# A change to a kernel

A Trainium2 kernel in Tile for eight cores. Each change is traced through the code before it is run; then its result is given, and at the end why.

## The inputs

From the reference program:

~~~python
kernel_name = 'mk_vit_tower_postln_d1_tok_img1024_r4_1adfb1'
~~~

The reference program's inputs, by name, type and shape, before any split over the cores:

~~~text
x: bfloat16 [64, 3, 96, 96]
L0_tok_ln1_g: bfloat16 [768]
L0_tok_ln1_b: bfloat16 [768]
L0_tok_W_proj: bfloat16 [768, 256]
L0_tok_b_proj: bfloat16 [256]
L0_tok_ln2_g: bfloat16 [256]
L0_tok_ln2_b: bfloat16 [256]
L0_tok_cls_token: bfloat16 [1, 1, 256]
L0_tok_pos_emb: bfloat16 [1, 37, 256]
L0_attn_Wq: bfloat16 [256, 256]
L0_attn_bq: bfloat16 [256]
L0_attn_Wk: bfloat16 [256, 256]
L0_attn_bk: bfloat16 [256]
L0_attn_Wv: bfloat16 [256, 256]
L0_attn_bv: bfloat16 [256]
L0_attn_Wo: bfloat16 [256, 256]
L0_attn_bo: bfloat16 [256]
L0_ffn_W_qkv: bfloat16 [256, 768]
L0_ffn_b_qkv: bfloat16 [768]
L0_ffn_W_gate: bfloat16 [256, 8]
L0_ffn_b_gate: bfloat16 [8]
L0_ffn_W_experts: bfloat16 [8, 256, 256]
L0_ffn_b_experts: bfloat16 [8, 256]
~~~

## The kernel

This version passes the check below.

~~~python
import numpy as np
import ml_dtypes
import concourse.bass as bass
import concourse.tile as tile
from concourse import mybir
BF = mybir.dt.bfloat16
F32 = mybir.dt.float32
ALU = mybir.AluOpType
ACT = mybir.ActivationFunctionType
AX = mybir.AxisListType
NWARM = 6
LAG = 5.0
def input_shard_spec():
    return {"x": (("core_a", "core_b", "hbm"), None, None, None)}
def _consts():
    c = np.zeros((128, 128 + 5 * 74 + 2), np.float32)
    for p in range(128):
        c[p, 498 + (p // 16) % 2] = 1.0
    c[:, :128] = np.eye(128)
    for u, base in enumerate((0, 64)):
        for j in range(37):
            c[base + j, 128 + (2 * u) * 74 + j] = 1.0
            c[base + j, 128 + (2 * u + 1) * 74 + 37 + j] = 1.0
    for j in range(74):
        c[j % 37, 128 + 4 * 74 + j] = 1.0
        c[37 + (j % 37 == 0), 128 + 4 * 74 + j] = 1.0
    return c.astype(ml_dtypes.bfloat16)
def kernel(tc, ins, outs):
    nc = tc.nc
    out = outs[0]
    V, S, P, T, Y = nc.vector, nc.scalar, nc.gpsimd, nc.tensor, nc.sync
    cst_d = nc.inline_tensor(_consts(), "cst_tab")
    from contextlib import ExitStack
    es = ExitStack()
    with es:
        W = es.enter_context(tc.sbuf_pool(name="wts", bufs=1))
        wk = es.enter_context(tc.sbuf_pool(name="work", bufs=2))
        ps = es.enter_context(tc.psum_pool(name="ps", bufs=4))
        def bank(q):
            return ps.tile([128, 512], F32, name=f"ps{q}", tag=f"ps{q}", bufs=(3, 3, 1)[q])
        X3 = W.tile([72, 2, 1536], BF, name="X3")
        Wr = W.tile([128, 2, 3, 256], BF, name="Wr")
        g1 = W.tile([128, 6], BF, name="g1")
        b1 = W.tile([128, 6], BF, name="b1")
        cst = W.tile([128, 128 + 372], BF, name="cst")
        x = ins["x"]
        ones = W.tile([128, 128], BF, name="ones")
        V.memset(ones[:], 1.0)
        warm = W.tile([128, 512], BF, name="warm")
        V.memset(warm[:], 0.0)
        wb = bank(1)
        for _ in range(NWARM):
            T.matmul(wb[:], ones[:], warm[:], start=True, stop=True)
        GB = W.tile([128, 6, 96], BF, name="GB")
        V.memset(GB[:], 0.0)
        xv = x[:, :, :, :].rearrange("(q b) c (h ph) w -> q (b c h) (ph w)", q=2, ph=16)
        Y.dma_start(out=X3[:, 0, :], in_=xv[0])
        S.dma_start(out=cst[:], in_=cst_d[:, :])
        S.dma_start(out=Wr[:].rearrange("p f c e -> p f (c e)"),
                    in_=ins["L0_tok_W_proj"][:, :].rearrange("(f p c) e -> p f (c e)", f=2, c=3))
        S.preload_act_table_set("natural_log_exp_and_others")
        Y.dma_start(out=g1[:].rearrange("p (f c) -> p f c", f=2),
                    in_=ins["L0_tok_ln1_g"][:].rearrange("(f p c) -> p f c", f=2, c=3), allow_slow_non_contiguous=True)
        Y.dma_start(out=X3[:, 1, :], in_=xv[1])
        Y.dma_start(out=b1[:].rearrange("p (f c) -> p f c", f=2),
                    in_=ins["L0_tok_ln1_b"][:].rearrange("(f p c) -> p f c", f=2, c=3), allow_slow_non_contiguous=True)
        ident = cst[:, 0:128]
        sel = [cst[:, 128 + 74 * i:128 + 74 * (i + 1)] for i in range(4)]
        araw = []
        for n in ("Wq", "Wk", "Wv", "Wo"):
            t = W.tile([128, 2, 256], BF, name="raw" + n)
            Y.dma_start(out=t[:], in_=ins["L0_attn_" + n][:, :].rearrange("(o p) i -> p o i", p=128))
            araw.append(t)
        ROWS = W.tile([128, 4, 256], BF, name="ROWS")
        V.memset(ROWS[:], 0.0)
        bprow, bqrow, bq2row, borow = [ROWS[:, i, :] for i in range(4)]
        bgrow = W.tile([128, 8], BF, name="bgrow")
        V.memset(bgrow[:], 0.0)
        BE = W.tile([128, 256], BF, name="BE")
        V.memset(BE[:], 0.0)
        GPr = W.tile([39, 512], BF, name="GPr")
        V.memset(GPr[:], 0.0)
        P.dma_start(out=bprow[0:1], in_=ins["L0_tok_b_proj"][:].unsqueeze(0))
        P.dma_start(out=GPr[37:38, 0:256], in_=ins["L0_tok_ln2_g"][:].unsqueeze(0))
        P.dma_start(out=GPr[0:37, 256:512], in_=ins["L0_tok_pos_emb"][0])
        P.dma_start(out=GPr[37:38, 256:512], in_=ins["L0_tok_ln2_b"][:].unsqueeze(0))
        P.dma_start(out=GPr[38:39, 256:512], in_=ins["L0_tok_cls_token"][0])
        Y.dma_start(out=bqrow[0:1], in_=ins["L0_attn_bq"][:].unsqueeze(0))
        Y.dma_start(out=borow[0:1], in_=ins["L0_attn_bo"][:].unsqueeze(0))
        bvc = W.tile([128, 2], BF, name="bvc")
        Y.dma_start(out=bvc[:], in_=ins["L0_attn_bv"][:].rearrange("(o p) -> p o", p=128), allow_slow_non_contiguous=True)
        Wf = W.tile([128, 2, 768], BF, name="Wf")
        Y.dma_start(out=Wf[:], in_=ins["L0_ffn_W_qkv"][:, :].rearrange("(o p) i -> p o i", p=128))
        Y.dma_start(out=bq2row[0:1], in_=ins["L0_ffn_b_qkv"][0:256].unsqueeze(0))
        Wg = W.tile([128, 2, 8], BF, name="Wg")
        Y.dma_start(out=Wg[:], in_=ins["L0_ffn_W_gate"][:, :].rearrange("(o p) i -> p o i", p=128), allow_slow_non_contiguous=True)
        Y.dma_start(out=bgrow[0:1], in_=ins["L0_ffn_b_gate"][:].unsqueeze(0))
        Y.dma_start(out=BE[0:8, :], in_=ins["L0_ffn_b_experts"][:, :])
        Y.dma_start(out=BE[8:9, :], in_=ins["L0_ffn_b_qkv"][512:768].unsqueeze(0))
        We = W.tile([128, 8, 2, 256], BF, name="We")
        for e in range(0, 8, 2):
            Y.dma_start(out=We[:, e:e + 2].rearrange("p e o f -> p (e o) f"),
                        in_=ins["L0_ffn_W_experts"][e:e + 2].rearrange("e (o p) f -> p (e o) f", p=128))
        XT = [W.tile([128, 6, 2, 74], BF, name=f"XT{q}") for q in range(2)]
        for q in range(2):
            V.memset(XT[q][:, :, :, 0:74:37], 0.0)
        eps5 = W.tile([128, 1], F32, name="eps5")
        V.memset(eps5[:], 1e-5)
        R = W.tile([96, 4, 74], BF, name="R")
        P.memset(R[64:96], 1.0)
        e32 = W.tile([96, 96], BF, name="e32")
        P.memset(e32[:], 0.0)
        P.memset(e32[0:1, 32:33], 1.0)
        e32c = W.tile([96, 1], BF, name="e32c")
        P.memset(e32c[:], 0.0)
        P.memset(e32c[32:33, :], 1.0)
        g1f = W.tile([128, 6], F32, name="g1f")
        mask = W.tile([128, 2], F32, name="mask")
        P.tensor_copy(mask[:], cst[:, 498:500])
        Wr6 = Wr[:].rearrange("p f c e -> p (f c) e")
        vps, epsvs = [None, None], [None, None]
        Wp = W.tile([128, 6, 256], BF, name="Wp")
        CB = W.tile([96, 256], BF, name="CB")
        Xw = [W.tile([72, 6, 256], BF, name=f"Xw{q}") for q in range(2)]
        SQ = [W.tile([128, 6, 148], BF, name=f"sq{q}") for q in range(2)]
        XF = [t[:].rearrange("p j u t -> p j (u t)") for t in XT]
        def x_windows(q):
            V.tensor_copy(Xw[q][:].rearrange("p w (a r) -> p w a r", a=16), X3[:, q, :].rearrange("p (a w r) -> p w a r", a=16, w=6))
        def x_transpose(q):
            tiles = []
            for f in range(2):
                t = bank(q)
                tb = t[:, 0:216].bitcast(BF)
                for w in range(6):
                    T.transpose(tb[:, w * 72:(w + 1) * 72], Xw[q][:, w, f * 128:(f + 1) * 128], ident[0:72, 0:72])
                tiles.append(tb)
            return tiles
        def x_evac(q, tiles):
            for f in range(2):
                src_ = tiles[f].rearrange("p (w b c h) -> p c b h w", w=6, b=4, c=3)
                dst_ = XT[q][:, 3 * f:3 * f + 3].rearrange("p c u (b t) -> p c (u b) t", b=2)[:, :, :, 1:37].rearrange("p c b (h w) -> p c b h w", w=6)
                (V.tensor_copy, S.copy)[f](dst_, src_)
            xa, sa = XF[q], SQ[q]
            V.tensor_tensor(sa[:, 0:3], xa[:, 0:3], xa[:, 0:3], op=ALU.mult)
            S.square(sa[:, 3:6], xa[:, 3:6])
        def x_sums(q):
            sp = bank(q)
            for k in range(2):
                for j in range(6):
                    T.matmul(sp[0:64, k * 148:(k + 1) * 148], ones[:, 0:64], (XF[q], SQ[q])[k][:, j, :],
                             start=(j == 0), stop=(j == 5))
            return sp
        def x_stats(q, sp):
            Rq = R[:, 2 * q:2 * q + 2, :].rearrange("p a b -> p (a b)")
            m2 = wk.tile([64, 148], F32, name="m2")
            S.activation(m2[:], sp[0:64, 0:148], ACT.Square, scale=1.0 / 768)
            V.tensor_scalar(Rq[0:32], sp[0:32, 0:148], 1.0 / 768, None, op0=ALU.mult)
            var = wk.tile([64, 148], F32, name="var")
            V.scalar_tensor_tensor(var[:], sp[0:64, 148:296], 1.0 / 768, m2[:], op0=ALU.mult, op1=ALU.subtract)
            lnv = wk.tile([64, 148], F32, name="lnv")
            S.activation(lnv[32:64], var[32:64], ACT.Ln, bias=eps5[32:64])
            S.activation(Rq[32:64], lnv[32:64], ACT.Exp, scale=0.5)
        def x_proj(q):
            vps[q] = [bank(q)[0:74, 0:256] for _ in range(2)]
            for pr in range(2):
                for j in range(6):
                    T.matmul(vps[q][pr], XT[q][:, j, pr, :], Wp[:, j, :], start=(j == 0), stop=False)
        def x_bias(q):
            for pr in range(2):
                T.matmul(vps[q][pr], R[:, 2 * q + pr, :], CB[:], start=False, stop=True)
            stp = bank(q)
            for u in range(2):
                T.matmul(stp[0:74, u:u + 1], R[:, 2 * q + u, :], e32c[:], start=True, stop=True)
            epsv = wk.tile([74, 2], F32, name="epsv")
            S.activation(epsv[:], stp[0:74, 0:2], ACT.Square, scale=float(np.sqrt(1e-5)))
            epsvs[q] = epsv
        WqT = W.tile([128, 2, 256], BF, name="WqT")
        WkT = W.tile([128, 2, 256], BF, name="WkT")
        WvT = W.tile([128, 2, 256], BF, name="WvT")
        WoT = W.tile([128, 2, 256], BF, name="WoT")
        GP = W.tile([74, 512], BF, name="GP")
        G2, PB = GP[:, 0:256], GP[:, 256:512]
        boB = W.tile([74, 256], BF, name="boB")
        bvb = W.tile([128, 2, 74], BF, name="bvb")
        P.tensor_copy(bvb[:], bvc[:].unsqueeze(2).broadcast_to([128, 2, 74]))
        ones2 = W.tile([128, 148], BF, name="ones2")
        P.memset(ones2[:], 1.0)
        def prep_w(wi, q):
            pt = bank(q)
            ptb = pt[:, 0:256].bitcast(BF).rearrange("p (i o) -> p i o", i=2)
            for it in range(2):
                for o in range(2):
                    T.transpose(ptb[:, it, o * 128:(o + 1) * 128], araw[wi][:, o, it * 128:(it + 1) * 128], ident)
            S.copy([WqT, WkT, WvT, WoT][wi][:], ptb)
        def prep_gp(q):
            gp = bank(q)
            T.matmul(gp[0:74, :], cst[0:39, 424:498], GPr[:], start=True, stop=True)
            S.copy(GP[:], gp[0:74, :])
        def prep_bo(q):
            pb = bank(q)
            for it in range(2):
                T.matmul(pb[0:74, 0:256], bvb[:, it, :], WoT[:, it, :], start=(it == 0), stop=False)
            T.matmul(pb[0:74, 0:256], ones[:, 0:74], borow[:], start=False, stop=True)
            S.copy(boB[:], pb[0:74, 0:256])
        ET = mybir.EngineType
        class LN:
            def __init__(self, dst, src, eps):
                self.dst, self.src, self.eps = dst, src, eps
            def stats(self):
                st = wk.tile([74, 2, 6], F32, name="st", bufs=4)
                self.mv = wk.tile([74, 2, 2], F32, name="mv", bufs=4)
                for u in range(2):
                    V.bn_stats(st[:, u], self.src[u])
                for u in range(2):
                    V.bn_aggr(self.mv[:, u], st[:, u])
            def rstd(self):
                mv = self.mv
                l = wk.tile([74, 2], F32, name="l", bufs=4)
                self.rs = rs = wk.tile([74, 2], F32, name="rs", bufs=4)
                if self.eps is None:
                    S.activation(l[:], mv[:, :, 1], ACT.Ln, bias=eps5[0:74])
                else:
                    V.tensor_tensor(l[:], mv[:, :, 1], self.eps, op=ALU.add)
                    S.activation(l[:], l[:], ACT.Ln)
                S.activation(rs[:], l[:], ACT.Exp, scale=-0.5)
            def apply(self):
                rs, mv = self.rs, self.mv
                nm = wk.tile([74, 1], F32, name="nmr", bufs=4)
                V.scalar_tensor_tensor(nm[:], mv[:, 1, 0:1], -1.0, rs[:, 1:2], op0=ALU.mult, op1=ALU.mult)
                V.tensor_scalar(self.dst[0], self.src[0], mv[:, 0, 0:1], rs[:, 0:1], op0=ALU.subtract, op1=ALU.mult)
                S.activation(self.dst[1], self.src[1], ACT.Identity, scale=rs[:, 1:2], bias=nm[:])
        def transpose_to(dst, src, q):
            t = bank(q)
            tb = t[:, 0:148].bitcast(BF).rearrange("p (u f q) -> p u f q", u=2, f=2)
            for u in range(2):
                for ft in range(2):
                    T.transpose(tb[:, u, ft, :], src[:, u, ft * 128:(ft + 1) * 128], ident[0:74, 0:74])
            S.copy(dst, tb)
        h_tm = W.tile([74, 4, 256], BF, name="h_tm")
        hres = W.tile([74, 4, 256], BF, name="hres")
        hT = W.tile([128, 4, 2, 74], BF, name="hT")
        h2 = W.tile([74, 4, 256], BF, name="h2")
        h2T = W.tile([128, 4, 2, 74], BF, name="h2T")
        fin = [W.tile([74, 256 + 8 * (i == 3)], BF, name=f"fin{i}") for i in range(4)]
        P.memset(fin[3][:, 256:264], 0.0)
        RZ = [W.tile([128, 2, 2, 16], F32, name=f"RZ{q}") for q in range(2)]
        PAD = 32
        half1 = W.tile([128, 101], BF, name="half1")
        P.memset(half1[:], 0.0)
        P.memset(half1[0:37, 0:64], 1.0)
        P.memset(half1[64:101, 64:101], 1.0)
        def order(later, earlier):
            tc.add_manual_dep(later.ins, earlier.ins.name, mybir.DependencyInfo(mybir.DependencyClass.NoSync, mybir.DependencyReason.DATA), reason="psum bank")
        class Attn:
            def __init__(self, li, xT, wq, wk_, wv, bq):
                self.li, self.xT, self.wq, self.wk, self.wv, self.bq = li, xT, wq, wk_, wv, bq
                self.V = W.tile([128, 4, 16, 17], BF, name=f"V{li}")
                P.memset(self.V[:, :, :, 16:17], 1.0)
                self.Pt = []
                for q in range(2):
                    t = W.tile([128, 1184 + PAD], BF, name=f"Pt{li}{q}")
                    P.memset(t[:, 1184:], 1.0)
                    self.Pt.append(t)
                self.QK = [W.tile([128, 6, 2, 74], BF, name=f"QK{li}{q}") for q in range(2)]
                self.A = [[W.tile([128, 256], BF, name=f"A{li}{q}{a}") for a in range(2)] for q in range(2)]
                self.sb, self.bk = [None, None], [None, None]
            def qk(self, q):
                xq, QK = self.xT[:, 2 * q:2 * q + 2], self.QK[q]
                t = bank(q)
                for ft in range(2):
                    for it in range(2):
                        T.matmul(t[:, ft * 148:(ft + 1) * 148].rearrange("p (u c) -> p u c", u=2), self.wk[:, it, ft * 128:(ft + 1) * 128],
                                 xq[:, :, it, :], start=(it == 0), stop=(it == 1))
                S.copy(QK[:, 2:6:3].rearrange("p s u c -> p s (u c)"), t[:, 0:296].rearrange("p (s c) -> p s c", s=2))
                tq = []
                for ft in range(2):
                    o_ = bank(q)[:, 0:148]
                    tq.append(o_)
                    T.matmul(o_, self.bq[:, ft * 128:(ft + 1) * 128], ones2[:], start=True, stop=False)
                    for it in range(2):
                        T.matmul(o_.rearrange("p (u c) -> p u c", u=2), self.wq[:, it, ft * 128:(ft + 1) * 128], xq[:, :, it, :], start=False, stop=(it == 1))
                for ft, par in ((0, 0), (1, 1), (1, 0), (0, 1)):
                    o_ = QK[:, 3 * ft + par].rearrange("p u c -> p (u c)")
                    if par == 0:
                        V.tensor_scalar(o_, tq[ft], mask[:, 0:1], None, op0=ALU.mult)
                    else:
                        S.mul(o_, tq[ft], mask[:, 1:2])
            def v(self, q):
                xq = self.xT[:, 2 * q:2 * q + 2]
                t = bank(2)
                for u in range(2):
                    for it in range(2):
                        T.matmul(t[0:64, u * 256:(u + 1) * 256], xq[:, u, it, 0:64], self.wv[:, it, :], start=(it == 0), stop=(it == 1))
                    for it in range(2):
                        T.matmul(t[64:101, u * 256:(u + 1) * 256], xq[:, u, it, 37:74], self.wv[:, it, :], start=(it == 0), stop=(it == 1))
                V.tensor_copy(self.V[0:101, 2 * q:2 * q + 2, :, 0:16], t[0:101].rearrange("p (u h d) -> p u h d", u=2, h=16))
            @staticmethod
            def place(i, u, ft):
                return (i, (u * 2 + ft) * 74) if i < 3 else (ft, 296 + u * 74)
            def score(self, q, i, u, ft, D):
                sb, QK, last = self.sb[q], self.QK[q], D is None
                r = slice(32 * i, 32 * i + 32)
                b_, o_ = self.place(i, u, ft)
                c = slice(o_, o_ + 74)
                d = slice((u * 2 + ft) * 74, (u * 2 + ft) * 74 + 74)
                mm = []
                mm.append(T.matmul(sb[b_][0:64, c], QK[r, 3 * ft + 2, u, 0:64],
                                   QK[r, 3 * ft:3 * ft + 2, u, 0:37], start=True, stop=last, tile_position=(32 * i, 0)))
                if not last:
                    mm.append(T.matmul(sb[b_][0:64, c], half1[:, 0:64], D[i][:, d], start=False, stop=True, tile_position=(0, 0)))
                mm.append(T.matmul(sb[b_][64:101, c], QK[r, 3 * ft + 2, u, 37:74],
                                   QK[r, 3 * ft:3 * ft + 2, u, 37:74], start=True, stop=last, tile_position=(32 * i, 64)))
                if not last:
                    mm.append(T.matmul(sb[b_][64:101, c], half1[:, 64:101], D[i][:, d], start=False, stop=True, tile_position=(0, 64)))
                return mm
            def scores(self, q, D=None):
                sb = self.sb[q] = [bank(q) for _ in range(3)]
                first = []
                for ft in range(2):
                    for u in range(2):
                        for i in range(3):
                            first += self.score(q, i, u, ft, D)
                for p_ in first[:-1]:
                    order(first[-1], p_)
                seen = wk.tile([128, 1], F32, name="seen")
                rd = V.tensor_copy(seen[64:65], sb[2][64:65, 295:296])
                for ft in range(2):
                    for u in range(2):
                        for s_ in self.score(q, 3, u, ft, D):
                            tc.add_manual_dep(s_.ins, rd.ins.name, mybir.DependencyInfo(mybir.DependencyClass.Sync, mybir.DependencyReason.DATA), reason="psum bank")
            def exps(self, q):
                for b_ in (2, 0, 1):
                    n = 444 if b_ < 2 else 296
                    S.activation(self.Pt[q][0:101, b_ * 444:b_ * 444 + n], self.sb[q][b_][0:101, 0:n], ACT.Exp, scale=0.25)
            def row_max(self, q):
                QK, D = self.QK[q], []
                idq = wk.tile([128, 37], BF, name="idq", bufs=1)
                V.tensor_tensor(idq[:], ident[:, 0:37], ident[:, 64:101], op=ALU.add)
                for i in range(4):
                    r = slice(32 * i, 32 * i + 32)
                    t = bank(q)
                    for g in range(8):
                        u, ft, par = g // 4, (g // 2) % 2, g % 2
                        T.matmul(t[0:64, g * 37:(g + 1) * 37], QK[r, 3 * ft + par, u, 0:64],
                                 QK[r, 3 * ft + 2, u, 0:37], start=True, stop=True, tile_position=(32 * i, 0))
                        T.matmul(t[64:101, g * 37:(g + 1) * 37], QK[r, 3 * ft + par, u, 37:74],
                                 QK[r, 3 * ft + 2, u, 37:74], start=True, stop=True, tile_position=(32 * i, 64))
                    mx = wk.tile([128, 8], F32, name="mx")
                    V.tensor_reduce(mx[0:101], t[0:101, 0:296].rearrange("p (g k) -> p g k", g=8), axis=AX.X, op=ALU.max)
                    V.tensor_scalar(mx[0:101], mx[0:101], -1.0, None, op0=ALU.mult)
                    d = wk.tile([128, 296], BF, name=f"D{i}", bufs=1)
                    P.memset(d[:], 0.0)
                    V.tensor_tensor(d[0:101].rearrange("p (g k) -> p g k", g=8), mx[0:101].unsqueeze(2).broadcast_to([101, 8, 37]),
                                    idq[0:101].unsqueeze(1).broadcast_to([101, 8, 37]), op=ALU.mult)
                    D.append(d)
                return D
            def pv(self, q):
                Pt = self.Pt[q]
                bk = self.bk[q] = [bank(q), bank(q)]
                for i in range(4):
                    for ft in range(2):
                        for par in range(2):
                            h = 8 * ft + 2 * i + par
                            for ab in range(2):
                                for u in range(2):
                                    kb, M = 64 * ab, (64, 37)[u]
                                    b_, o_ = self.place(i, u, ft)
                                    off = b_ * 444 + o_ + par * 37
                                    T.matmul(bk[ab][64 * u:64 * u + M, h * 17:h * 17 + 17], Pt[kb:kb + 37, off:off + M],
                                             self.V[kb:kb + 37, 2 * q + u, h, :], start=True, stop=True, tile_position=(kb, 64 * u))
            def norm(self, q):
                for ab in range(2):
                    ov = self.bk[q][ab][:, 0:272].rearrange("p (h d) -> p h d", h=16)
                    rz = RZ[q][0:101, self.li, ab]
                    V.reciprocal(rz, ov[0:101, :, 16])
                    V.tensor_tensor(self.A[q][ab][0:101, :].rearrange("p (h d) -> p h d", h=16), ov[0:101, :, 0:16],
                                    rz.unsqueeze(2).broadcast_to([101, 16, 16]), op=ALU.mult)
        at1 = Attn(0, hT, WqT, WkT, WvT, bqrow)
        at2 = Attn(1, h2T, Wf[:, :, 0:256], Wf[:, :, 256:512], Wf[:, :, 512:768], bq2row)
        Cs = [W.tile([74, 2, 128], BF, name=f"C{q}") for q in range(2)]
        for q in range(2):
            P.memset(Cs[q][:], 0.0)
            P.memset(Cs[q][:, :, 8:9], 1.0)
        class Stream:
            def __init__(self, q):
                self.q = q
                self.sl = slice(2 * q, 2 * q + 2)
                self.aT = W.tile([128, 2, 2, 74], BF, name=f"aT{q}")
                self.zn = W.tile([74, 2, 256], BF, name=f"zn{q}")
                self.xs = W.tile([128, 8, 2, 148], BF, name=f"xs{q}")
                self.Cb = W.tile([128, 9, 148], BF, name=f"Cb{q}")
            def e_stats(self):
                self.ln = LN([self.zn[:, 0], self.zn[:, 1]], vps[self.q], epsvs[self.q][:])
                self.ln.stats()
            def ln_rstd(self):
                self.ln.rstd()
            def ln_apply(self):
                self.ln.apply()
            def e_h(self):
                zn, hq = self.zn, h_tm[:, self.sl, :]
                V.tensor_tensor(zn[:], zn[:], G2.unsqueeze(1).broadcast_to([74, 2, 256]), op=ALU.mult)
                V.tensor_tensor(hq, zn[:], PB.unsqueeze(1).broadcast_to([74, 2, 256]), op=ALU.add)
            def e_res(self):
                hq = h_tm[:, self.sl, :]
                P.tensor_tensor(hres[:, self.sl, :], hq, boB[:].unsqueeze(1).broadcast_to([74, 2, 256]), op=ALU.add)
            def e_T(self):
                transpose_to(hT[:, self.sl], h_tm[:, self.sl, :], self.q)
            def sel_T(self):
                q, A = self.q, at1.A[self.q]
                t = bank(q)
                tv = t[:, 0:296].rearrange("p (u f q) -> p u f q", u=2, f=2)
                for u in range(2):
                    for ft in range(2):
                        for ab in range(2):
                            T.matmul(tv[:, u, ft, :], A[ab][0:101, ft * 128:(ft + 1) * 128], sel[2 * u + ab][0:101], start=(ab == 0), stop=(ab == 1))
                S.copy(self.aT[:], tv)
            def res(self):
                self.r_ = [bank(self.q)[0:74, 0:256] for _ in range(2)]
                for u in range(2):
                    T.matmul(self.r_[u], ident[0:74, 0:74], hres[:, 2 * self.q + u, :], start=True, stop=False)
            def wo(self):
                for u in range(2):
                    for it in range(2):
                        T.matmul(self.r_[u], self.aT[:, u, it, :], WoT[:, it, :], start=False, stop=(it == 1))
                self.ln = LN([h2[:, 2 * self.q + u, :] for u in range(2)], self.r_, None)
            def ln_stats(self):
                self.ln.stats()
            def h2_T(self):
                transpose_to(h2T[:, self.sl], h2[:, self.sl, :], self.q)
            def g_logits(self):
                q = self.q
                lg = bank(2)
                self.lv = lg[0:74, 0:16].rearrange("p (u e) -> p u e", u=2)
                for u in range(2):
                    for it in range(2):
                        T.matmul(self.lv[:, u], h2T[:, 2 * q + u, it, :], Wg[:, it, :], start=(it == 0), stop=False)
                    T.matmul(self.lv[:, u], ones[:, 0:74], bgrow[:], start=False, stop=True)
            def g_soft(self):
                lv = self.lv
                m8 = wk.tile([74, 2, 8], F32, name="m8")
                nm = wk.tile([74, 2], F32, name="nm")
                ex = wk.tile([74, 2, 8], F32, name="ex")
                sm = wk.tile([74, 2], F32, name="sm")
                em = wk.tile([74, 2, 8], F32, name="em")
                for u in range(2):
                    V.max(m8[:, u], lv[:, u])
                V.tensor_scalar(nm[:], m8[:, :, 0], -1.0, None, op0=ALU.mult)
                for u in range(2):
                    S.activation(ex[:, u], lv[:, u], ACT.Exp, bias=nm[:, u:u + 1], accum_out=sm[:, u:u + 1])
                self.m8, self.ex, self.sm, self.em = m8, ex, sm, em
            def g_comb(self):
                lv, m8, ex, sm, em = self.lv, self.m8, self.ex, self.sm, self.em
                V.reciprocal(sm[:], sm[:])
                for u in range(2):
                    V.scalar_tensor_tensor(em[:, u], lv[:, u], m8[:, u, 1:2], ex[:, u], op0=ALU.is_ge, op1=ALU.mult)
                for u in range(2):
                    V.tensor_scalar(Cs[self.q][:, u, 0:8], em[:, u], sm[:, u:u + 1], None, op0=ALU.mult)
            def g_bcast(self, half):
                C, e0, n = Cs[self.q], 4 * half, 4 + half
                cbp = bank(2)[:, 0:n * 74].bitcast(BF)
                for k in range(n):
                    for u in range(2):
                        e = e0 + k
                        w_ = C[:, u, e:e + 1].broadcast_to([74, 128]) if e < 8 else C[:, u]
                        T.transpose(cbp[:, (2 * k + u) * 74:(2 * k + u + 1) * 74], w_, ident[0:74, 0:74])
                S.copy(self.Cb[:, e0:e0 + n], cbp.rearrange("p (e c) -> p e c", c=148))
            def g_xs(self, half):
                es = slice(4 * half, 4 * half + 4)
                for ft in range(2):
                    V.tensor_tensor(self.xs[:, es, ft].rearrange("p e (u t) -> p e u t", u=2), self.Cb[:, es].rearrange("p e (u t) -> p e u t", u=2),
                                    h2T[:, self.sl, ft].unsqueeze(1).broadcast_to([128, 4, 2, 74]), op=ALU.mult)
            def check(self):
                q = self.q
                rz = RZ[q][0:101].rearrange("p l a h -> p (l a h)")
                big = wk.tile([128, 64], F32, name="big")
                bad = wk.tile([128, 64], BF, name="bad")
                P.tensor_scalar(big[0:101], rz, 1e-30, 1e30, op0=ALU.is_lt, op1=ALU.mult)
                P.tensor_tensor(bad[0:101], big[0:101], rz, op=ALU.add)
                t = bank(q)
                T.matmul(t[0:74, 0:64], ones[0:101, 0:74], bad[0:101], start=True, stop=True)
                m = wk.tile([74, 8], F32, name="m")
                V.max(m[:], t[0:74, 0:64])
                V.tensor_scalar(fin[3][:, 256 + q:257 + q], m[:, 0:1], 1e20, None, op0=ALU.is_ge)
            def again(self):
                self.safe(at1)
                self.res()
                self.sel_T()
                self.wo()
                self.ln_stats()
                self.ln_rstd()
                self.ln_apply()
                self.h2_T()
                self.safe(at2)
                self.g_logits()
                self.g_soft()
                self.g_comb()
                for u in range(2):
                    self.g_bcast(u)
                    self.g_xs(u)
                self.moe(0)
                self.moe(1)
                self.moe_sum()
                self.o_T()
                self.ln_stats()
                self.ln_rstd()
                self.ln_apply()
            def safe(self, a):
                q = self.q
                a.qk(q)
                a.v(q)
                D = a.row_max(q)
                a.scores(q, D)
                a.exps(q)
                a.pv(q)
                a.norm(q)
            def moe(self, half):
                q = self.q
                if half == 0:
                    self.fm = bank(q)
                fm = self.fm
                if half == 1:
                    for ft in range(2):
                        fs = slice(ft * 128, (ft + 1) * 128)
                        T.matmul(fm[:, ft * 148:(ft + 1) * 148], BE[:, fs], self.Cb[:, 8, :], start=False, stop=False)
                for e in range(4 * half, 4 * half + 4):
                    for it in range(2):
                        for ft in range(2):
                            fs = slice(ft * 128, (ft + 1) * 128)
                            T.matmul(fm[:, ft * 148:(ft + 1) * 148], We[:, e, it, fs], self.xs[:, e, it, :], start=(e + it + ft == 0), stop=False)
            def moe_sum(self):
                q, fm = self.q, self.fm
                self.xo = wk.tile([128, 2, 2, 74], BF, name="xo")
                for u in range(2):
                    for ft in range(2):
                        fs = slice(ft * 128, (ft + 1) * 128)
                        for ab in range(2):
                            T.matmul(fm[:, (ft * 2 + u) * 74:(ft * 2 + u + 1) * 74], at2.A[q][ab][0:101, fs], sel[2 * u + ab][0:101],
                                     start=False, stop=(u + ft + ab == 3))
                V.tensor_tensor(self.xo[:], fm[:, 0:296].rearrange("p (f u t) -> p f u t", f=2, u=2), h2T[:, self.sl].rearrange("p u f t -> p f u t"), op=ALU.add)
            def o_T(self):
                rb = [bank(self.q)[0:74, 0:128].bitcast(BF) for _ in range(2)]
                for u in range(2):
                    for ft in range(2):
                        T.transpose(rb[u][:, ft * 128:(ft + 1) * 128], self.xo[:, ft, u, :], ident)
                self.ln = LN([fin[2 * self.q + u][:, 0:256] for u in range(2)], rb, None)
        every = [W.tile([74, 8, 256 + 8 * (i == 3)], BF, name=f"every{i}") for i in range(4)]
        ov = out[:, :, :].rearrange("(r a two) t e -> a (two t) r e", r=8, two=2)
        def gather(q):
            mine = range(2 * q, 2 * q + 2)
            with tc.collective(replica_groups=[list(range(8))], shared_outs=[every[i][:] for i in mine], sems=2) as cc:
                inc = [cc.remote_dma_broadcast_einops(every[i][:], fin[i][:], remote_sem=cc.sems[i % 2], repeat="R p f -> S p R f") for i in mine]
                for i in mine:
                    cc.wait_inc(cc.sems[i % 2], inc[i % 2], acquire=[every[i][:]])
            for i in mine:
                (Y, (Y, S)[q])[i % 2].dma_start(out=ov[i], in_=every[i][:, :, 0:256])
        st = [Stream(q) for q in range(2)]
        def steps(q, t):
            s = st[q]
            L = []
            def add(dt, fn, *a):
                L.append((t + dt, q, fn, a))
            add(0.0, s.e_stats)
            add(1.0, s.ln_rstd)
            add(1.7, s.ln_apply)
            add(2.4, s.e_h)
            add(3.2, s.e_T)
            for a, b in ((at1, 4.1), (at2, 14.4)):
                add(b, a.qk, q)
                add(b + 0.7, a.v, q)
                add(b + 1.5, a.scores, q)
                add(b + 2.4, a.exps, q)
                add(b + 3.0, a.pv, q)
                add(b + 4.4, a.norm, q)
            add(5.5, s.e_res)
            add(8.4, s.res)
            add(9.5, s.sel_T)
            add(10.4, s.wo)
            add(11.2, s.ln_stats)
            add(12.2, s.ln_rstd)
            add(12.9, s.ln_apply)
            add(13.5, s.h2_T)
            add(14.5, s.g_logits)
            add(15.1, s.g_soft)
            add(15.9, s.g_comb)
            add(16.2, s.g_bcast, 0)
            add(16.3, s.g_xs, 0)
            add(16.4, s.g_bcast, 1)
            add(16.5, s.g_xs, 1)
            add(19.0, s.check)
            add(17.5, later, s.moe, 0)
            add(17.5, later, s.moe, 1)
            add(20.6, s.moe_sum)
            add(22.9, s.o_T)
            add(23.5, s.ln_stats)
            add(24.5, s.ln_rstd)
            add(25.2, s.ln_apply)
            add(25.8, gather, q)
            sl = slice(2 * q, 2 * q + 2)
            add(0.1, fill, XF[q][:, 0:3, :], 2)
            add(0.1, fill, SQ[q][:, 3:6, :], 2)
            add(0.1, fill, Wp[:, 0:2, :], 2)
            add(4.0, fill, hT[:, sl], 2)
            add(5.8, fill, at1.QK[q][:, 3:6], 2)
            add(7.0, fill, at1.Pt[q][0:101, 0:512], 2)
            add(7.0, fill, at1.Pt[q][0:101, 672:1184], 2)
            add(9.0, fill, at1.A[q][1][0:101, :], 3)
            add(10.0, fill, s.aT[:], 8)
            add(14.2, fill, h2T[:, sl], 2)
            add(16.0, fill, at2.QK[q][:, 3:6], 2)
            add(17.2, fill, at2.Pt[q][0:101, 0:512], 2)
            add(17.2, fill, at2.Pt[q][0:101, 672:1184], 2)
            if q == 0:
                add(18.9, fill, at2.A[q][1][0:101, :], 4)
            return L
        def now(fn, *a):
            fn(*a)
        def later(fn, *a):
            with tc.high_priority(-50000):
                fn(*a)
        fl = ps.tile([128, 512], F32, name="fill", tag="fill", bufs=1)
        def fill(dep, n):
            k, m = dep.shape[0], dep.shape[1]
            parts = [dep[:, j] for j in range(m)] if len(dep.shape) > 2 else [dep[:, 0:m // 2], dep[:, m // 2:m]]
            with tc.high_priority(-100000):
                for _ in range(n):
                    for p_ in parts:
                        T.matmul(fl[:, 0:p_.free_size()], ones[0:k, :], p_, start=True, stop=True)
        with tc.manual_schedule(engines={ET.PE, ET.DVE, ET.Activation}):
            x_windows(0)
            t0 = x_transpose(0)
            S.copy(g1f[:], g1[:])
            x_evac(0, t0)
            x_windows(1)
            sp0 = x_sums(0)
            t1 = x_transpose(1)
            S.mul(GB[:, :, 0:1], g1[:].unsqueeze(2), -1.0)
            S.copy(GB[:, :, 32:33], b1[:].unsqueeze(2))
            x_stats(0, sp0)
            cb = bank(1)
            T.matmul(cb[0:96, 0:256], e32[:], bprow[0:96], start=True, stop=False)
            for j in range(6):
                V.tensor_scalar(Wp[:, j, :], Wr6[:, j, :], g1f[:, j:j + 1], None, op0=ALU.mult)
                T.matmul(cb[0:96, 0:256], GB[:, j, :], Wr6[:, j, :], start=False, stop=(j == 5))
            S.copy(CB[:], cb[0:96, 0:256])
            x_proj(0)
            x_evac(1, t1)
            x_bias(0)
            prep_gp(2)
            sp1 = x_sums(1)
            x_stats(1, sp1)
            x_proj(1)
            x_bias(1)
        L = steps(0, 0.0) + steps(1, LAG)
        L += [(1.2, 0, prep_w, (0, 0)), (1.8, 0, prep_w, (1, 0)), (3.3, 0, prep_w, (2, 0)), (5.0, 0, prep_w, (3, 1)), (5.2, 0, prep_bo, (1,))]
        for _, _, fn, a in sorted(L, key=lambda x: x[0]):
            fn(*a)
        flag = W.tile([1, 1], mybir.dt.int32, name="flag")
        V.tensor_reduce(flag[:], every[3][0:1, :, 256:258], axis=AX.XY, op=ALU.max)
        fl = nc.values_load(flag[:], min_val=0, max_val=1)
        with tc.If(fl == 1, preferred_fallthrough_block=False):
            for q in range(2):
                st[q].again()
            for q in range(2):
                gather(q)
~~~

## The check

Each version is built for the chip and then run in the instruction-level simulator with its race detector on. The run must end, and the outputs must be finite and agree with the reference within bounds. A version can fail by a data race, a semaphore race, a deadlock, NaN or inf, wrong values, a read of memory that it has not written, or a refusal by the build. The simulator fills memory that was never written with NaN and refuses most reads of bytes that still belong to an earlier tile. Tile gives a tile its slot at its first write; tiles of one tag take their slots in the order in which the code first writes them, while other ready work may be reordered; a deadlock over slots is found when the kernel is built.

## Change 1, to the kernel above

~~~diff
--- before.py
+++ after.py
@@ -222,7 +222,7 @@
                 else:
                     V.tensor_tensor(l[:], mv[:, :, 1], self.eps, op=ALU.add)
                     S.activation(l[:], l[:], ACT.Ln)
-                S.activation(rs[:], l[:], ACT.Exp, scale=-0.5)
+                self.rs_op = S.activation(rs[:], l[:], ACT.Exp, scale=-0.5)
             def apply(self):
                 rs, mv = self.rs, self.mv
                 nm = wk.tile([74, 1], F32, name="nmr", bufs=4)
@@ -328,10 +328,12 @@
                     for u in range(2):
                         for s_ in self.score(q, 3, u, ft, D):
                             tc.add_manual_dep(s_.ins, rd.ins.name, mybir.DependencyInfo(mybir.DependencyClass.Sync, mybir.DependencyReason.DATA), reason="psum bank")
-            def exps(self, q):
+            def exps(self, q, after=None):
                 for b_ in (2, 0, 1):
                     n = 444 if b_ < 2 else 296
-                    S.activation(self.Pt[q][0:101, b_ * 444:b_ * 444 + n], self.sb[q][b_][0:101, 0:n], ACT.Exp, scale=0.25)
+                    ex = S.activation(self.Pt[q][0:101, b_ * 444:b_ * 444 + n], self.sb[q][b_][0:101, 0:n], ACT.Exp, scale=0.25)
+                    if after is not None:
+                        order(ex, after.ln.rs_op)
             def row_max(self, q):
                 QK, D = self.QK[q], []
                 idq = wk.tile([128, 37], BF, name="idq", bufs=1)
@@ -568,8 +570,9 @@
                 add(b, a.qk, q)
                 add(b + 0.7, a.v, q)
                 add(b + 1.5, a.scores, q)
-                add(b + 2.4, a.exps, q)
-                add(b + 3.0, a.pv, q)
+                after = st[1 - q] if (a is at1) == (q == 1) else None
+                add(b + 2.4 if after is None else (12.25 + LAG, 12.25 - LAG)[q], a.exps, q, after)
+                add(b + 3.2, a.pv, q)
                 add(b + 4.4, a.norm, q)
             add(5.5, s.e_res)
             add(8.4, s.res)
~~~

### Trace

1. The hunks in order.
 - `LN.rstd` keeps the final Exp activation as `self.rs_op`. No buffer changes.
 - `exps` gains `after=None` and adds `order(ex, after.ln.rs_op)`, a NoSync edge between two ScalarE instructions. It reads `sb` banks and writes `Pt`, as before.
 - `steps` computes `after`, moves some `exps` entries to `(12.25 + LAG, 12.25 - LAG)[q]`, and moves every `pv` from `b + 3.0` to `b + 3.2`. The PSUM tags are ps0 and ps1, and the SBUF tiles are `at1.Pt` and `at2.Pt`.

2. Which entries move? The test is `(a is at1) == (q == 1)`.
 - q=0, at1: True == False, so `after` is None and exps stays at 4.1+2.4 = 6.5.
 - q=0, at2: False == False, so `after` is st[1] and exps is at 0+17.25 = 17.25 (it was 16.8).
 - q=1, at1: True == True, so `after` is st[0] and exps is at 5+7.25 = 12.25 (it was 11.5).
 - q=1, at2: None, with exps at 5+16.8 = 21.8.

3. Does `after.ln.rs_op` exist when it is read, and is it the intended one? For q=1 at1 at 12.25, st[0] has run `wo` at 10.4, which sets a new `self.ln`, then `ln_stats` at 11.2 and `ln_rstd` at 12.2. So `rs_op` is set, 0.05 earlier. For q=0 at2 at 17.25, st[1] has run `wo` at 15.4 and `ln_rstd` at 17.2, so it is set too. No AttributeError arises, and the later instruction points at an already traced one.

4. Can the new edges form a cycle? st[0]'s second rstd depends on `wo`, `aT` and at1 of stream 0, none of which reads stream 1's exps. st[1]'s second rstd depends on at1 of stream 1, not on at2 of stream 0. Both ends sit on ScalarE, and code order already agrees with the edge. The Trainium skill states that the ScalarE queue is strict FIFO, so a NoSync edge there needs no semaphore. This closes.

5. Do ps0 and ps1 slots still come free, three each? `scores` for q=1 at1 takes three ps1 slots at 10.6. They are freed by exps at 12.25, and pv at 7.3+5 = 12.3 takes two. No other `bank(1)` call falls between, since the next is `res` at 13.4. For q=0 at2, scores at 15.9 takes three and exps at 17.25 frees them.

6. The pv move to 14.4+3.2 = 17.6 puts it after `moe` at 17.5, where it was at 17.4 and so before. Thus `fm` is now first written ahead of the two pv banks. Does that lock? The slots are fm 1 plus `bk` 2 = 3. `fm` needs `We`, `Cb`, `xs` and `BE`, from `g_xs` at 16.5 and earlier, and none of those needs pv. `norm` at 18.8 frees the pv banks, then `check` at 19.0 takes one, then `moe_sum` at 20.6 finishes `fm`. The low priority of `later` only delays the moe matmuls; they stay able to run. Stream 1 repeats this with moe at 22.5 and pv at 22.6, again three slots. No cycle is found.

7. Which other entries touch `Pt`, and do they stay behind exps? The lines are `add(7.0, fill, at1.Pt[q][0:101, 0:512], 2)`, its companion on 672:1184, and the pair `add(17.2, fill, at2.Pt[q]...)`. These dt values are not altered.
 - q=0, at1: fill at 7.0, exps at 6.5. Written first.
 - q=1, at1: fill at 5+7.0 = 12.0, exps at 12.25. The fill comes first.
 - q=0, at2: fill at 17.2, exps at 17.25. The fill comes first.
 - q=1, at2: fill at 22.2, exps at 21.8. Written first.

8. Who has written `at1.Pt[1]` by entry 12.0? The constructor does only `P.memset(t[:, 1184:], 1.0)`, which covers the 32 pad columns 1184 to 1215. The columns 0:1184 are written by `exps` alone: 0:444, 444:888 and 888:1184. The fill reads 0:512 in two halves, 0:256 and 256:512, and 672:1184 as 672:928 and 928:1184. Not one of those bytes has an earlier writer. `W` is entered with `bufs=1`, and every `Pt` has its own name and so its own slot, so no earlier run of exps left data there; `again` comes much later.

9. Could scheduling put the fill behind exps anyway? `fill` runs under `tc.high_priority(-100000)`, so its matmuls may be placed late. But Tile takes dependencies in traced order: the fill's read is traced before exps' write, so it gets no read-after-write on exps, and exps gets a write-after-read on the fill. `S.activation(self.Pt[q][0:101, ...])` must therefore wait for the fill matmuls. On every schedule the matmul `T.matmul(fl[:, 0:p_.free_size()], ones[0:k, :], p_, ...)` streams unwritten columns as its moving operand.

10. Does it matter that `fl` is never read? Only for the outputs: no result uses the fill bank, so output values alone would stay right. The check names a read of memory that the version has not written as a failure in itself, and the simulator's fill for such memory is NaN. The same holds for `at2.Pt[0]` at 17.2.

11. The remaining places. Fills on `A` for q=0 at 9.0 and 18.9 come after norm at 8.5 and 18.8, and for q=1 at 14.0 after norm at 13.5. QK fills at 5.8 and 16.0 come after qk at 4.1 and 14.4. pv always follows exps: 7.3 after 6.5, 12.3 after 12.25, 17.6 after 17.25 and 22.6 after 21.8. In `safe`, `a.exps(q)` keeps `after=None`. These close.

12. Weighing up. The edges, slots and `ln` lookup hold. The fault that remains is certain on every schedule: the warm-keeping fills of `at1.Pt[1]` (12.0 before 12.25) and `at2.Pt[0]` (17.2 before 17.25) read columns that nothing has written. It would be met first at stream 1's first attention, as an unwritten read. The forecast is a failure by a read of never-written memory.

Verdict before the run: it reads memory that it has not written, or goes out of bounds (chance of passing: 5 in 100).

### Result

The version read memory that it had not written, or went out of bounds.

~~~text
concourse.bass_interp.WorkerFailure: Worker process crashed during simulation: 1 (exit code 1), 2 (exit code 1), 3 (exit code 1), 4 (exit code 1), 5 (exit code 1), 6 (exit code 1), 7 (exit code 1), 8 (exit code 1)
Worker 1 raised RuntimeError: Attempt to read data for sbuf tensor Pt01_219 (id: 62) accessed memory that's uninitialized
(The other workers' errors are in this exception's `raised`, and on stderr.)
~~~

## Trying a fix

Steps 7 and 8 found this fault: `Pt01_219` is the tile `Pt{li}{q}` with li 0 and q 1, which is `at1.Pt[1]`, read as uninitialized by the fill at 12.0. The repair must trace both pairs of `Pt` fills behind the moved `exps`.

~~~diff
--- before.py
+++ after.py
@@ -605,12 +605,12 @@
             add(4.0, fill, hT[:, sl], 2)
             add(5.8, fill, at1.QK[q][:, 3:6], 2)
-            add(7.0, fill, at1.Pt[q][0:101, 0:512], 2)
-            add(7.0, fill, at1.Pt[q][0:101, 672:1184], 2)
+            add(7.3, fill, at1.Pt[q][0:101, 0:512], 2)
+            add(7.3, fill, at1.Pt[q][0:101, 672:1184], 2)
             add(9.0, fill, at1.A[q][1][0:101, :], 3)
             add(10.0, fill, s.aT[:], 8)
             add(14.2, fill, h2T[:, sl], 2)
             add(16.0, fill, at2.QK[q][:, 3:6], 2)
-            add(17.2, fill, at2.Pt[q][0:101, 0:512], 2)
-            add(17.2, fill, at2.Pt[q][0:101, 672:1184], 2)
+            add(17.3, fill, at2.Pt[q][0:101, 0:512], 2)
+            add(17.3, fill, at2.Pt[q][0:101, 672:1184], 2)
             if q == 0:
                 add(18.9, fill, at2.A[q][1][0:101, :], 4)
~~~

The fills now follow `exps` in both streams: 7.3 after 6.5, 12.3 after 12.25, 17.3 after 17.25 and 22.3 after 21.8. They take no new bank, since all write `fl`. The remaining risk is the change's own order: `moe` at 17.5 now takes its bank before `pv` at 17.6, at low priority. Three slots still suffice, and the new ScalarE edges follow code order, so a pass is likely. Chance of passing: 88 in 100.

The patched version passed the check.

The pass confirms that with all four fills moved each `Pt` column they read is written first, and that the bank order of `moe` and `pv` holds in the simulator; the patched version was not run on a chip. The patch cures the fault and keeps the whole change. It gives up the fills' old times, also for `at1.Pt[0]` and `at2.Pt[1]`, which were in order already. The `at2` pair was not tested alone.

## Why change 1 failed

The deciding rule, reading only written memory, is the check's own and is printed under its heading. Dependencies follow traced order, so a read traced ahead of the first write gets no wait on it. Before the change the order of times protected these lines: for q=1 of `at1`, 11.5 stood before 12.0, and for q=0 of `at2`, 16.8 before 17.2.

Only the checker objects: the fill writes the bank `fl`, which nothing reads, with `start=True`, so stale columns reach no output. Not run on a chip.

The trace in hindsight. Step 8 decided it, with the 12.0 and 12.25 of step 7, and step 9 holds: traced order keeps the fill ahead of the write. The result bears out step 10's answer that a read whose result is discarded still counts. The same reversal on `at2.Pt[0]` was named by no message. The patch leaves the slot order of step 6 alone, and the patched version passed, so no deadlock lay there. No deciding step rested on left-out lines.

To carry over. When an entry in a time-sorted list is moved later, compare the new time, per stream, with every other entry that reads the tile it writes first, filler matmuls with discarded results included.
